# A change to a kernel

A Trainium2 kernel in raw Bass. Each change is traced through the code before it is run; then its result is given, and at the end why.

## The inputs

From the reference program:

~~~python
kernel_name = 'mk_lm_tower_d1_tok_ids1024_r4_21d450'
~~~

The reference program's inputs, by name, type and shape:

~~~text
x: int32 [32, 256]
L0_tok_codebook: float32 [2048, 256]
L0_tok_W1: float32 [256, 1024]
L0_tok_b1: float32 [1024]
L0_tok_W2: float32 [1024, 256]
L0_tok_b2: float32 [256]
L0_attn_q_w: float32 [1024, 256]
L0_attn_k_w: float32 [256, 256]
L0_attn_v_w: float32 [256, 256]
L0_attn_o_w: float32 [256, 1024]
L0_attn_dw_r: float32 [256, 1, 7]
L0_attn_pw_r: float32 [256, 256]
L0_attn_dw_i: float32 [256, 1, 7]
L0_attn_pw_i: float32 [256, 256]
L0_attn_gate_w: float32 [256, 256]
L0_attn_alpha_raw: float32 [1]
L0_ffn_gate_weight: float32 [64, 256]
L0_ffn_e_bias: float32 [64]
L0_ffn_w1: float32 [64, 128, 256]
L0_ffn_w2: float32 [64, 256, 128]
L0_ffn_w3: float32 [64, 128, 256]
L0_ffn_shared_gate: float32 [256, 256]
L0_ffn_shared_up: float32 [256, 256]
L0_ffn_shared_down: float32 [256, 256]
~~~

## The kernel

This version passes the check below. Parts that the changes do not touch are left out, as marked.

~~~python
from contextlib import ExitStack
import numpy as np
import concourse.bass as bass
from concourse import mybir
F32 = mybir.dt.float32
F32R = mybir.dt.float32r
F16 = mybir.dt.float16
I32 = mybir.dt.int32
ALU = mybir.AluOpType
ACT = mybir.ActivationFunctionType
AX = mybir.AxisListType.X
P = 128
B, N, D = 32, 256, 256
T = B * N
TILES = T // P
DH = D // P
# ... lines 17 to 22 left out
TAPS = 7
# ... lines 24 to 26 left out
NH, NKV, HD = 16, 4, 64
GROUPS = TILES // 8
E, TOPK, NG, TG, FF, CAP = 64, 8, 8, 4, 128, 256
# ... lines 30 to 35 left out
CREDIT = 2
# ... lines 37 to 40 left out
class Chain:
    def __init__(self, eng, sem):
        self.eng, self.sem, self.n = eng, sem, 0
    def mark(self, ins):
        ins.then_inc(self.sem, 1)
        self.n += 1
        return self.n
    def reach(self, n):
        self.eng.wait_ge(self.sem, n)
    def link(self, ins):
        self.reach(self.mark(ins))
    def restart(self):
        self.reach(self.n)
        self.eng.sem_clear(self.sem)
# ... lines 55 to 91 left out
    before = (np.arange(NG)[None, :] < np.arange(NG)[:, None]).astype(float)
# ... lines 93 to 102 left out
def build(nc, d, out, sizes):
    ctx = ExitStack()
    with ctx:
        def sb(name, shape, dt=F32):
            return ctx.enter_context(nc.sbuf_tensor(name, shape, dt))
        def sem(name):
            return ctx.enter_context(nc.semaphore(name))
        k = Kept()
        k.dve_chain, k.act_chain, k.pool_chain = sem("dve_chain"), sem("act_chain"), sem("pool_chain")
        k.table = nc.dram_tensor("code_table", [CODES, 2 * D], F32)
        k.token_rows = nc.dram_tensor("token_rows", [T, XW], F32)
        k.z = sb("z", [P, TILES * D])
        k.const = sb("const", [P, sizes["c_f32"]])
        k.idft_high = sb("idft_high", [4 * HIGH, 2, 2, P])
        k.c16 = sb("c16", [P, sizes["c_f16"]], F16)
# ... lines 118 to 129 left out
        k.idx = sb("idx", [P, TILES], I32)
        k.alpha_raw = sb("alpha_raw", [P, 1])
# ... lines 132 to 145 stand in the diff
    def __init__(self, nc, tag):
        self.nc, self.tag, self.ctx = nc, tag, ExitStack()
    def __enter__(self):
        return self
    def __exit__(self, *a):
        return self.ctx.__exit__(*a)
    def sb(self, name, shape, dt=F32):
        return self.ctx.enter_context(self.nc.sbuf_tensor(f"{self.tag}_{name}", shape, dt))
    def bank(self, name, dt=F32):
        return self.ctx.enter_context(self.nc.psum_tensor(f"{self.tag}_ps_{name}", [P, 512], dt))
    def banks(self, name, n):
        return self.ctx.enter_context(self.nc.psum_tensor(f"{self.tag}_ps_{name}", [P, n, 512], F32))
    def sems(self, names):
        return [self.ctx.enter_context(self.nc.semaphore(f"{self.tag}_{n}")) for n in names.split()]
    def block(self):
        return self.ctx.enter_context(self.nc.Block())
def stage_a(nc, d, k):
    with Stage(nc, "a") as st:
        w1_loaded, w2_loaded, c_loaded = st.sems("w1_loaded w2_loaded c_loaded")
        codes_loaded = st.sems("codes0 codes1 codes2 codes3")
        row_stored = st.sems("row_stored0 row_stored1")
        stages = st.sems("up_done gelu_done down_done row_read var_ready rstd_ready row_ready")
        up_done, gelu_done, down_done, row_read, var_ready, rstd_ready, row_ready = stages
        up = [st.bank(f"up{i}") for i in range(2)]
        down = [st.bank(f"down{i}") for i in range(2)]
# ... lines 171 to 184 left out
        def _(sp):
            for s in stages:
                sp.sem_inc(s, CREDIT)
# ... lines 188 to 195 left out
            sp.dma_start(b2, d["tok_b2"].partition_broadcast(P)).then_inc(w2_loaded, 16)
            for g in range(1, 4):
                load_codes(g)
            sp.dma_start(k.const[:, :], d["c_f32"]).then_inc(c_loaded, 16)
            sp.dma_start(k.idft_high[:, :, :, :], d["c_high"].rearrange("p (a b c) -> p a b c", a=2, b=2)
                         ).then_inc(c_loaded, 16)
# ... lines 202 to 207 stand in the diff
                for r in range(4):
                    sp.wait_ge(row_ready, done(g * 4 + r))
                    sp.dma_start(k.table[bass.ds(g * 512 + r * P, P), :], rows[r % 2]).then_inc(row_stored[r % 2], 16)
# ... lines 211 to 213 left out
        def _(pe):
            def body(g):
                for h in range(HC):
                    pe.wait_ge(gelu_done, done(g * HC + (h - 2)))
                    for c in range(DH):
                        mm = nc.tensor.matmul(up[h % 2][:, :], w1[:, c, h * P:(h + 1) * P],
                                              codes_T[:, c, bass.ds(g * 512, 512)], start=c == 0, stop=c == DH - 1)
                    mm.then_inc(up_done, 1)
                for r in range(4):
                    if r == 0:
                        pe.wait_ge(gelu_done, done(g * HC + (HC - 1)))
                        pe.wait_ge(w2_loaded, 16 * 2)
                    pe.wait_ge(row_read, done(g * 4 + (r - 2)))
                    for h in range(HC):
                        mm = nc.tensor.matmul(down[r % 2][:, 0:D], hid[:, h, r * P:(r + 1) * P], w2[:, h, :],
# ... lines 229 to 238 left out
        def _(act):
            act.wait_ge(w1_loaded, 16 * 2)
            with act.Fori(0, 4) as g:
                for h in range(HC):
# ... lines 243 to 245 left out
                    nc.scalar.activation(hid[:, h, :], up[h % 2][:, :], ACT.Gelu_apprx_tanh,
                                         bias=b1[:, h:h + 1]).then_inc(gelu_done, 1)
            act.wait_ge(c_loaded, 16 * 5)
            nc.scalar.activation(k.alpha[:, 0:1], k.alpha_raw[:, :], ACT.Sigmoid)
        @block.gpsimd
        def _(pool):
            pool.wait_ge(c_loaded, 16 * 5)
            with pool.Fori(0, 8) as i:
                for par in range(2):
                    pool.wait_ge(var_ready, done(2 * i + par))
                    pool.sem_inc(k.pool_waited, 1)
                    nc.gpsimd.tensor_tensor(rstd[par], veps[par], k.cols[:, 4:5], ALU.pow).then_inc(rstd_ready, 1)
        @block.vector
        def _(dve):
            ch = Chain(dve, k.dve_chain)
            dve.wait_ge(w2_loaded, 16 * 2)
            with dve.Fori(0, 4) as g:
                for r in range(4):
# ... lines 264 to 266 left out
                    nc.vector.tensor_tensor(row[:, D:2 * D], down[r % 2][:, 0:D], b2, ALU.add).then_inc(row_read, 1)
# ... lines 268 to 273 left out
                                                    ALU.subtract, ALU.mult))
                    nc.vector.tensor_tensor(row[:, D:2 * D], row[:, 0:D], row[:, D:2 * D], ALU.add).then_inc(row_ready, 1)
# ... lines 276 to 291 stand in the diff
        conv = [st.sb(f"conv{i}", [P, DH, 2, 8, HIGH]) for i in range(2)]
        act_in = [st.sb(f"gelu{i}", [P, DH, 2, 2, 4 * HIGH]) for i in range(2)]
# ... lines 294 to 301 left out
        BATCHES, PAIRS = B, B // 2
        @block.sync
# ... lines 304 to 312 stand in the diff
                nc.gpsimd.tensor_copy(tile_idx[slot][:, :], k.idx[:, bass.ds(s * 2, 2)]).then_inc(idx_ready, 1)
                pool.wait_ge(idx_ready, s + 1)
                pool.sem_inc(k.pool_waited, 1)
                for t in range(2):
                    nc.gpsimd.indirect_dma_start(rows[slot][:, t, :], None, k.table[:, :],
                                                 bass.IndirectOffsetOnAxis(ap=tile_idx[slot][:, t:t + 1], axis=0),
                                                 bounds_check=CODES - 1).then_inc(rows_gathered[slot], 16)
            def z_add(s, c):
                pool.wait_ge(summed, done(s))
                pool.sem_inc(k.pool_waited, 1)
                nc.gpsimd.tensor_tensor(k.z[:, bass.ds(s * 2 * D, 2 * D)], k.z[:, bass.ds(s * 2 * D, 2 * D)],
                                        total[c % 4][:, :], ALU.add).then_inc(z_done, 1)
            def free_slot(s):
                pool.wait_ge(dft_done, done(s))
# ... lines 327 to 332 stand in the diff
                free_slot(c)
                gather(c + 4, c)
# ... lines 335 to 344 left out
        def _(pe):
            def spectrum(i, c):
                s, slot = 4 * i + c, c % 4
                pe.wait_ge(rows_gathered[slot], i * 32 + 32 * (c // 4 + 1))
                pe.wait_ge(high_copied, done(s - 1))
# ... lines 350 to 353 left out
                mm.then_inc(dft_done, 1)
            def gate_up(pair):
                pe.wait_ge(low_copied, done(2 * pair + 1))
                pe.wait_ge(gate_ready, done(pair - 1))
                for o in range(DH):
                    for c in range(DH):
                        mean = k.low_T[:, c, bass.ds(pair * 4 * LOWC, 4 * LOWC)].rearrange("p (q n) -> p q n", n=2 * LOW)[:, :, 0]
                        mm = nc.tensor.matmul(gate_ps[:, o * 8:(o + 1) * 8], gate_w[:, c, o * P:(o + 1) * P], mean,
                                              start=c == 0, stop=c == DH - 1)
                mm.then_inc(gate_mm, 1)
            def gate_turn(s, u, pair):
                pe.wait_ge(gate_ready, done(pair))
                pe.wait_ge(gate_copied, done(s - 1))
# ... lines 367 to 371 left out
                mm.then_inc(gate_turned, 1)
            def mixing(s, u, pair, pair_par):
                if u == 0:
                    pe.wait_ge(gelu_done, done(pair))
                pe.wait_ge(mixed_copied, done(s - 2))
                for r in range(2):
                    for c in range(DH):
                        mm = nc.tensor.matmul(mix_ps[0:4 * HIGH, u, r * D:(r + 1) * D], act_in[pair_par][:, c, r, u, :],
                                              pw[:, r, c, :], start=c == 0, stop=c == DH - 1)
                mm.then_inc(mixed, 1)
            def inverse(s, u):
                pe.wait_ge(mixed_copied, done(s))
                pe.wait_ge(summed, done(s - 2))
# ... lines 385 to 388 left out
                mm.then_inc(back_mm, 1)
            def body(i, j, last=PAIRS):
# ... lines 391 to 401 left out
                inverse(s, 0)
# ... lines 403 to 409 stand in the diff
            for c in range(2):
# ... lines 411 to 418 left out
        def _(act):
            def unpack(s, slot, u, pair, pair_par):
                act.wait_ge(dft_done, done(s))
                spec = spec_ps[:, :, 0:2 * SPEC].rearrange("p c (t n) -> p c t n", t=2)
                nc.scalar.activation(k.low_T[:, :, bass.ds(s * 2 * LOWC, 2 * LOWC)].rearrange("p c (t n) -> p c t n", t=2),
                                     spec[:, :, :, 0:LOWC], ACT.Copy).then_inc(low_copied, 1)
                act.wait_ge(conv_done, done(pair - 2))
# ... lines 426 to 429 left out
                ins.then_inc(high_copied, 1)
                nc.scalar.activation(k.z[:, bass.ds(s * 2 * D, 2 * D)].rearrange("p (t n) -> p t n", t=2),
                                     rows[slot][:, :, D:2 * D], ACT.Copy).then_inc(kept, 1)
            def tap0(s, pair, pair_par):
                act.wait_ge(high_copied, done(s))
                act.wait_ge(gelu_done, done(pair - 2))
# ... lines 436 to 440 left out
                last.then_inc(first_tap, 1)
            def gate_fn(pair):
                act.wait_ge(gate_mm, done(pair))
                act.wait_ge(gate_turned, done(2 * pair - 1))
                nc.scalar.activation(spread[:, :, :], gate_ps[:, 0:DH * 8].unsqueeze(2).to_broadcast([P, DH * 8, CHUNK]),
                                     ACT.Tanh, scale=0.5 / CHUNK).then_inc(gate_ready, 1)
            def gate_copy(s, slot, first=False):
                act.wait_ge(gate_turned, done(s))
                if not first:
                    act.wait_ge(summed, done(s - 4))
                nc.scalar.activation(gate[slot][:, :], turn_ps[:, :], ACT.Copy).then_inc(gate_copied, 1)
            def gelu(pair, pair_par, first=False):
                act.wait_ge(conv_done, done(pair))
                if not first:
                    act.wait_ge(mixed, done(pair * 2 - 3))
                nc.scalar.activation(act_in[pair_par][:, :, :, :, :].rearrange("p c r u n -> p (c r u n)"),
                                     conv[pair_par][:, :, :, :, :].rearrange("p c r q l -> p (c r q l)"), ACT.Gelu
                                     ).then_inc(gelu_done, 1)
            def mix_copy(s, u):
                act.wait_ge(mixed, done(s))
                act.wait_ge(back_mm, done(s - 2))
                nc.scalar.activation(mix[u][:, :, :].rearrange("p r n -> p (r n)"), mix_ps[0:4 * HIGH, u, :],
                                     ACT.Copy).then_inc(mixed_copied, 1)
            def body(i, j, last=PAIRS):
# ... lines 465 to 476 left out
                    tap0(s + 5, pair + 2, j % 2)
# ... lines 478 to 484 stand in the diff
                    unpack(2 * pair + u, 2 * pair + u, u, pair, pair)
# ... lines 486 to 497 left out
        def _(dve):
            ch = Chain(dve, k.dve_chain)
            def convolve(pair, par, marks, taps):
                if taps[0] == 1:
                    dve.wait_ge(first_tap, done(pair))
                for tap in taps:
                    for g in range(4):
# ... lines 505 to 508 left out
                        ins = nc.vector.scalar_tensor_tensor(
                            out=acc, in0=high[par][:, c, r, :, :, tap:tap + HIGH].rearrange("p u q l -> p (u q) l"),
                            scalar=dw[:, r, c, tap:tap + 1], in1=acc, op0=ALU.mult, op1=ALU.add)
                        if tap == TAPS - 1 and g == 3:
                            ins.then_inc(conv_done, 1)
                        else:
                            marks[g] = ch.mark(ins)
            def sum_up(s, slot):
                dve.wait_ge(back_mm, done(s))
                dve.wait_ge(gate_copied, done(s))
                if not (isinstance(s, int) and s < 4):
                    dve.wait_ge(z_done, done(s - 4))
                nc.vector.scalar_tensor_tensor(out=total[slot][:, :], in0=gate[slot][:, :], scalar=1.0,
                                               in1=back_ps[:, slot % 2, :], op0=ALU.add, op1=ALU.mult).then_inc(summed, 1)
# ... lines 523 to 529 left out
                    convolve(pair + 1, (j + 1) % 2, marks, (4, 5, 6))
                sum_up(s, 2 * j % 4)
# ... lines 532 to 538 stand in the diff
            ch.restart()
            rounds = PAIRS // 2 - 1
# ... lines 541 to 545 left out
                body(rounds, j, last=2 - j)
            sum_up(BATCHES - 1, 3)
# ... lines 548 to 562 stand in the diff
        v = [st.sb(f"v{i}", [P, NKV * HD]) for i in range(2)]
        prob = st.sb("prob", [P, 4, 4, P])
# ... lines 565 to 569 left out
        vals = st.sb("vals", [P, NH // 2, P])
# ... lines 571 to 573 left out
        INV = 1.0 / float(np.sqrt(HD))
        @block.sync
# ... lines 576 to 585 stand in the diff
                    pool.wait_ge(kv_mm, done(g - 2))
                    pool.sem_inc(k.pool_waited, 1)
                    nc.gpsimd.tensor_copy(rows[par][:, :, :], k.low_T[:, :, bass.ds(g * P, P)]).then_inc(rows_ready, 1)
        @block.tensor
        def _(pe):
            def q_product(g, par):
# ... lines 592 to 594 left out
                for hp in range(NH // 2):
                    for c in range(DH):
                        mm = nc.tensor.matmul(psA[:, hp // 4, hp % 4 * P:(hp % 4 + 1) * P], q_w[:, c, hp * P:(hp + 1) * P],
                                              rows[par][:, c, :], start=c == 0, stop=c == DH - 1)
                mm.then_inc(q_mm, 1)
            def kv_products(g, par):
                pe.wait_ge(out_copied, done(g - 2))
                pe.wait_ge(low_scaled, done(g - 1))
                for j in range(NKV):
                    for c in range(DH):
                        nc.tensor.matmul(psA[:, 2, j * P:(j + 1) * P], k_w[:, c, j * P:(j + 1) * P], rows[par][:, c, :],
                                         start=c == 0, stop=c == DH - 1)
                for c in range(DH):
                    nc.tensor.matmul(psA[:, 3, 0:NKV * HD], rows[par][:, c, :], v_w[:, c, :], start=c == 0, stop=c == DH - 1)
                for c in range(DH):
                    mm = nc.tensor.transpose(psA[:, 3, NKV * HD + c * P:NKV * HD + (c + 1) * P], rows[par][:, c, :], k.ident)
# ... lines 611 to 630 left out
            def values(g, par, more):
# ... lines 632 to 635 left out
                for jj in range(2):
                    for parity in range(2):
                        for half in range(2):
                            j = 2 * jj + half
                            mm = nc.tensor.matmul(psA[parity * HD:(parity + 1) * HD, jj, half * 2 * P:(half + 1) * 2 * P],
                                                  v[par][:, j * HD:(j + 1) * HD],
# ... lines 642 to 644 left out
            def out_product(g):
                pe.wait_ge(values_act, done(g))
                pe.wait_ge(values_dve, done(g))
                for hp in range(NH // 2):
                    mm = nc.tensor.matmul(psA[:, 2, 0:D], vals[:, hp, :], o_w[:, hp, :], start=hp == 0, stop=hp == NH // 2 - 1)
                mm.then_inc(out_mm, 1)
            def body(g, par, more=True):
# ... lines 652 to 655 left out
                    kv_products(g + 1, 1 - par)
                values(g, par, more)
# ... lines 658 to 664 stand in the diff
                    mm = nc.tensor.matmul(psA[:, hp // 4, hp % 4 * P:(hp % 4 + 1) * P], q_w[:, c, hp * P:(hp + 1) * P],
                                          rows[0][:, c, :], start=c == 0, stop=c == DH - 1)
# ... lines 667 to 675 left out
        def _(act):
# ... lines 677 to 680 left out
            def low_scale(g, par):
                act.wait_ge(kv_copied, done(g))
                act.wait_ge(out_copied, done(g - 2))
                nc.scalar.activation(low_rows[par][:, :], psA[:, 3, NKV * HD:], ACT.Copy, scale=k.alpha[:, 0:1]
                                     ).then_inc(low_scaled, 1)
            def exps(g):
                for n in range(4):
                    act.wait_ge(max_ready, done(g * 4 + n))
                    for i in range(4):
                        ins = nc.scalar.activation(prob[:, n, i, :], prob[:, n, i, :], ACT.Exp, scale=INV,
                                                   bias=shift[:, n, i:i + 1], accum_out=rsum[:, n, i:i + 1])
                    ins.then_inc(exp_done, 1)
            def body(g, par, more=True):
# ... lines 694 to 703 left out
                act.wait_ge(out_mm, done(g - 1))
                nc.scalar.activation(vals[:, 0:4, :].rearrange("p h n -> p (h n)"), psA[:, 0, :], ACT.Copy
# ... lines 706 to 711 stand in the diff
                                 ).then_inc(low_scaled, 1)
            exps(0)
# ... lines 714 to 719 left out
        def _(dve):
            ch = Chain(dve, k.dve_chain)
            def kv_copy(g, par):
                dve.wait_ge(kv_mm, done(g))
                nc.vector.tensor_copy(kT[par][:, :, :].rearrange("p j n -> p (j n)"), psA[:, 2, :])
                nc.vector.tensor_copy(v[par][:, :], psA[:, 3, 0:NKV * HD]).then_inc(kv_copied, 1)
# ... lines 726 to 741 left out
            def body(g, par, more=True):
# ... lines 743 to 754 left out
                    row_max(g + 1)
                dve.wait_ge(out_mm, done(g))
# ... lines 757 to 762 stand in the diff
            with dve.Fori(0, GROUPS // 2 - 1) as i:
                for par in range(2):
# ... lines 765 to 769 left out
def stage_d(nc, d, k, out):
    QT = 4
    STEPS = TILES // QT
    QE = QT * E
# ... lines 774 to 780 stand in the diff
                         "counted total_ready up_mm silu_done hidden_ready down_mm out_ready rows_ready pow_done split_done weights_split weighted")
# ... lines 782 to 791 stand in the diff
        xT_hi = [st.sb(f"xT_hi{i}", [P, DH, QT * P], F32R) for i in range(2)]
# ... lines 793 to 808 left out
        sel = st.sb("sel", [P, QE], F16)
        before = st.sb("before", [P, E], F16)
# ... lines 811 to 815 left out
        route_ps, count_ps = st.bank("route"), st.bank("count")
# ... lines 817 to 819 left out
        def _(sp):
            for s in stages:
# ... lines 822 to 831 stand in the diff
                    sp.wait_ge(rows_ready, done(s))
                    sp.wait_ge(x_ready, done(s))
                    sp.dma_start(k.token_rows[bass.ds(s * QT * P, QT * P), :].rearrange("(t p) n -> p t n", p=P),
                                 x[c][:, :, :]).then_inc(rows_stored[c], 16)
                    sp.wait_ge(out_ready, done(s))
                    sp.dma_start(out[bass.ds(s * QT * P, QT * P), :].rearrange("(t p) n -> p t n", p=P),
                                 res[par][:, :, :]).then_inc(out_stored[par], 16)
            for s in rows_stored:
                sp.wait_ge(s, 16 * (ROUNDS + 1))
            for s in out_stored:
# ... lines 842 to 847 stand in the diff
            def norm_factors(s):
                pool.wait_ge(var_ready, done(s))
                pool.sem_inc(k.pool_waited, 1)
                pool.wait_ge(x_ready, done(s - 1))
                pool.sem_inc(k.pool_waited, 1)
# ... lines 853 to 857 left out
                pool.sem_inc(k.pool_waited, 1)
                nc.gpsimd.tensor_tensor(shift[:, :], neg_mean[:, :], rstd[:, :], ALU.mult).then_inc(rstd_ready, 1)
            def split_x(s, par):
                pool.wait_ge(xT_ready, done(s))
                pool.sem_inc(k.pool_waited, 1)
                pool.wait_ge(up_mm, done(2 * s - 3))
                pool.sem_inc(k.pool_waited, 1)
# ... lines 865 to 868 left out
            def weights(s, slot):
                w = x[slot][:, :, D:XW]
                pool.wait_ge(weighted, done(s))
                pool.sem_inc(k.pool_waited, 1)
# ... lines 873 to 875 left out
                nc.gpsimd.tensor_tensor(w, w, winv[:, :].unsqueeze(2).to_broadcast([P, QT, E]), ALU.mult).then_inc(rows_ready, 1)
            def totals(s):
                pool.wait_ge(chosen, done(s))
                pool.sem_inc(k.pool_waited, 1)
                pool.wait_ge(counts_mm, done(s))
                pool.sem_inc(k.pool_waited, 1)
                for t in range(QT - 1):
                    ch.link(nc.gpsimd.tensor_tensor(before[:, :], before[:, :], sel[:, t * E:(t + 1) * E], ALU.add))
                nc.gpsimd.tensor_tensor(before[:, :], before[:, :], sel[:, (QT - 1) * E:QT * E], ALU.add).then_inc(total_ready, 1)
# ... lines 885 to 888 left out
            pool.wait_ge(counts_zeroed, 2)
# ... lines 890 to 909 left out
        def _(pe):
# ... lines 911 to 943 left out
            def down_product(s, par, tiles):
                if tiles[0] == 0:
                    pe.wait_ge(hidden_ready, done(s * 2 + 1))
                for t in tiles:
                    for f in range(2):
                        mm = nc.tensor.matmul(x_ps[:, t // 2, t % 2 * D:(t % 2 + 1) * D], hidden[par][:, f, t * P:(t + 1) * P],
                                              down[:, f, :], start=f == 0, stop=f == 1)
                if tiles[-1] == QT - 1:
                    mm.then_inc(down_mm, 1)
            def count(s):
# ... lines 954 to 956 left out
                for t in range(QT):
                    to = count_ps[:, t * E:(t + 1) * E]
                    nc.tensor.matmul(to, k.ones, before[:, :], start=True, stop=False)
                    for u in range(t):
                        nc.tensor.matmul(to, k.ones, sel[:, u * E:(u + 1) * E], start=False, stop=False)
                    mm = nc.tensor.matmul(to, k.tri, sel[:, t * E:(t + 1) * E], start=False, stop=True)
                mm.then_inc(counts_mm, 1)
            def body(i, c, left=STEPS):
# ... lines 965 to 973 left out
                if left > 1:
# ... lines 975 to 988 stand in the diff
                    body(i, c)
# ... lines 990 to 992 left out
        def _(act):
            def normalise(i, c):
# ... lines 995 to 997 left out
                for t in range(QT):
                    ins = nc.scalar.activation(x[slot][:, t, 0:D], h[slot][:, t, :], ACT.Identity, scale=rstd[:, t:t + 1],
                                               bias=shift[:, t:t + 1])
                ins.then_inc(x_ready, 1)
            def turn_copy(s, par):
                act.wait_ge(turned, done(s))
                act.wait_ge(up_mm, done(2 * s - 3))
                for to in (xT[par], xT_hi[par]):
                    ins = nc.scalar.activation(to[:, :, :].rearrange("p c n -> p (c n)"),
# ... lines 1007 to 1016 left out
            def body(i, c, left=STEPS):
# ... lines 1018 to 1022 left out
                    normalise(i, c + 2)
# ... lines 1024 to 1029 stand in the diff
            for to in (xT[0], xT_hi[0]):
                ins = nc.scalar.activation(to[:, :, :].rearrange("p c n -> p (c n)"),
# ... lines 1032 to 1041 left out
        def _(dve):
# ... lines 1043 to 1045 left out
            def token_norm(s, slot):
                dve.wait_ge(low_mm, done(s))
                dve.wait_ge(rstd_ready, done(s - 1))
                for b in range(2):
                    ch.mark(tt(h[slot][:, 2 * b:2 * b + 2, :].rearrange("p t n -> p (t n)"), low_ps[:, b, :],
                               k.z[:, bass.ds(s * QT * D + b * 2 * D, 2 * D)], ALU.add))
                ch.reach(ch.n)
                for t in range(QT):
                    ins = nc.vector.bn_stats(stats[:, t, :], h[slot][:, t, :])
                    if t == 0:
                        ins.then_inc(h_ready, 1)
                    else:
                        ch.mark(ins)
                ch.reach(ch.n)
                for t in range(QT):
                    ins = nc.vector.bn_aggr(mv[:, t, :], stats[:, t, :])
                ins.then_inc(var_ready, 1)
# ... lines 1063 to 1088 left out
            def choose(s):
                ch.reach(ch.n)
                ch.link(nc.vector.scalar_tensor_tensor(
                    out=biased[:, :].rearrange("p (g e) -> p g e", e=E // NG),
                    in0=l3[:, :].unsqueeze(2).to_broadcast([P, QT * NG, E // NG]), scalar=float(TG),
                    in1=biased[:, :].rearrange("p (g e) -> p g e", e=E // NG), op0=ALU.is_lt, op1=ALU.mult))
                for t in range(QT):
                    ch.mark(nc.vector.max(best[:, t, :], biased[:, t * E:(t + 1) * E]))
                ch.reach(ch.n)
                for t in range(QT):
                    ch.mark(nc.vector.match_replace(taken[:, t * E:(t + 1) * E], best[:, t, :],
                                                    biased[:, t * E:(t + 1) * E], NEG))
# ... lines 1101 to 1115 left out
            def result(i, c):
# ... lines 1117 to 1120 left out
                    ins = tt(res[par][:, 2 * b:2 * b + 2, :].rearrange("p t n -> p (t n)"), x_ps[:, b, :],
                             h[c][:, 2 * b:2 * b + 2, :].rearrange("p t n -> p (t n)"), ALU.add)
# ... lines 1123 to 1129 stand in the diff
            nc.vector.memset(before[:, :], 0.0).then_inc(counts_zeroed, 1)
# ... lines 1131 to 1137 stand in the diff
                    token_norm(s + 2, (c + 2) % ROUND)
                act_mul(s, par, 1)
                rank_groups(s, par)
                choose(s)
                weigh(s, c, par)
                if left > 1:
# ... lines 1144 to 1156 stand in the diff
                for c in range(ROUND):
                    body(i, c)
# ... lines 1159 to 1162 left out
def stage_e(nc, d, k, out):
    PAIRS, LEAD, AHEAD, ROUND = E // 2, 4, 3, 4
    LOOPS = (PAIRS - LEAD) // 2
    with Stage(nc, "e") as st:
        w_loaded = st.sems("w_loaded0 w_loaded1 w_loaded2 w_loaded3")
        gathered = st.sems("gathered0 gathered1 gathered2 gathered3")
        added = st.sems("added0 added1")
        stages = st.sems("indices_ready gi_ready counts_mm counts_copied bounds_ready tile_found picked compared turned xT_ready "
                         "gate_mm up_mm gate_ready hidden_ready down_mm weights_ready scaled")
        (indices_ready, gi_ready, counts_mm, counts_copied, bounds_ready, tile_found, picked, compared, turned, xT_ready,
         gate_mm, up_mm, gate_ready, hidden_ready, down_mm, weights_ready, scaled) = stages
        cts = st.sb("cts", [P, P], F16)
        bounds = st.sb("bounds", [P, 2])
        hot = st.sb("hot", [P, CAP], F16)
# ... lines 1177 to 1196 left out
        def _(sp):
            for s in stages:
                sp.sem_inc(s, CREDIT)
            def load(i, c):
                sp.dma_start(w[c][:, :], d["experts"][bass.ds(ROUND * i + c, 1), :, :].rearrange("a p n -> p (a n)")
                             ).then_inc(w_loaded[c], 16)
# ... lines 1203 to 1209 left out
        def _(pool):
            def gather(i, c):
                s, slot = ROUND * i + c, c % ROUND
                pool.wait_ge(gi_ready, done(s))
                pool.sem_inc(k.pool_waited, 1)
                if not (isinstance(s, int) and s < ROUND):
                    pool.wait_ge(turned, done(s - ROUND))
                    pool.sem_inc(k.pool_waited, 1)
# ... lines 1218 to 1221 left out
            def add(i, c):
                s, par = ROUND * i + c, c % 2
                pool.wait_ge(scaled, done(s))
                pool.sem_inc(k.pool_waited, 1)
                if not (isinstance(s, int) and s == 0):
                    pool.wait_ge(added[1 - par], 64 * i + 32 * ((c + 1) // 2))
                    pool.sem_inc(k.pool_waited, 1)
# ... lines 1229 to 1245 left out
            for s in added:
                pool.wait_ge(s, 32 * (E // 2))
        @block.tensor
        def _(pe):
# ... lines 1250 to 1277 left out
            def expand(i, c):
# ... lines 1279 to 1281 left out
                pe.wait_ge(w_loaded[slot], 16 * i + 16 * (c // ROUND + 1))
# ... lines 1283 to 1314 left out
        def _(act):
# ... lines 1316 to 1328 left out
            def gate_fn(s, par):
                act.wait_ge(gate_mm, done(s))
                act.wait_ge(hidden_ready, done(s - 2))
                nc.scalar.activation(gate[par][:, :], gate_ps[:, 0:CAP], ACT.Silu).then_inc(gate_ready, 1)
# ... lines 1333 to 1363 left out
        def _(dve):
# ... lines 1365 to 1404 left out
            def act_mul(i, c):
                s, par = ROUND * i + c, c % 2
                dve.wait_ge(gate_ready, done(s))
# ... lines 1408 to 1442 left out
def kernel(x, L0_tok_codebook, L0_tok_W1, L0_tok_b1, L0_tok_W2, L0_tok_b2, L0_attn_q_w, L0_attn_k_w, L0_attn_v_w,
# ... lines 1444 to 1454 left out
    dw = _np.stack([a_(L0_attn_dw_r)[:, 0], a_(L0_attn_dw_i)[:, 0]]).reshape(2, DH, P, TAPS).transpose(2, 0, 1, 3)
    k_T = a_(L0_attn_k_w).reshape(NKV, 1, HD, D).repeat(2, 1).reshape(NKV * 2 * HD, D).T
# ... lines 1457 to 1482 left out
~~~

## The check

Each version is built for the chip and then run in the instruction-level simulator with its race detector on. The run must end, and the outputs must be finite and agree with the reference within bounds. A version can fail by a data race, a semaphore race, a deadlock, NaN or inf, wrong values, a read of memory that it has not written, or a refusal by the build. The simulator fills memory that was never written with NaN and refuses most reads of bytes that still belong to an earlier tile.

## Change 1, to the kernel above

~~~diff
--- before.py
+++ after.py
@@ -132,14 +132,28 @@
         k.alpha = sb("alpha", [P, 1])
         k.low_T = sb("low_T", [P, DH, TILES * LOWC])
         k.att = sb("att", [P, GROUPS * D])
-        k.counts = sb("counts", [P, 1 + E * TILES], F16)
+        k.counts = sb("counts", [P, 2 + E * TILES], F16)
         k.gather_idx = sb("gather_idx", [P, E, HALVES], I32)
         k.scatter_idx = sb("scatter_idx", [P, E, HALVES], I32)
         k.zeros = sb("zeros", [P, HALVES * D])[:, :]
         k.trash_zeroed, k.trash_stored, k.pool_waited = sem("trash_zeroed"), sem("trash_stored"), sem("pool_waited")
-        stage_a(nc, d, k)
-        stage_b(nc, d, k)
-        stage_c(nc, d, k)
+        k.b_loaded, k.c_loaded, k.d_loaded = sem("b_loaded"), sem("c_loaded"), sem("d_loaded")
+        k.route = sb("route", [P, DH, E])
+        k.shared = sb("shared", [P, DH, 2 * D])
+        k.down = sb("down", [P, DH, D])
+        k.bias = sb("bias", [P, E])
+        k.o_w = k.counts[:, 0:NH * D].bitcast(F32).rearrange("p (c n) -> p c n", c=NH // 2)
+        with Stage(nc, "cw") as cw:
+            k.q_w = cw.sb("q_w", [P, DH, NH * HD])
+            k.k_w = cw.sb("k_w", [P, DH, NKV * 2 * HD])
+            k.v_w = cw.sb("v_w", [P, DH, NKV * HD])
+            with Stage(nc, "bw") as bw:
+                k.pw = bw.sb("pw", [P, 2, DH, D])
+                k.gate_w = bw.sb("gate_w", [P, DH, D])
+                k.dw = bw.sb("dw", [P, 2, DH, TAPS])
+                stage_a(nc, d, k)
+                stage_b(nc, d, k)
+            stage_c(nc, d, k)
         stage_d(nc, d, k, out)
         stage_e(nc, d, k, out)
 class Stage:
@@ -202,6 +216,9 @@
             sp.dma_start(k.c16[:, :], d["c_f16"]).then_inc(c_loaded, 16)
             sp.dma_start(k.idx[:, :], d["x"]).then_inc(c_loaded, 16)
             sp.dma_start(k.alpha_raw[:, :], d["alpha_raw"].partition_broadcast(P)).then_inc(c_loaded, 16)
+            sp.dma_start(k.pw[:, :, :, :], d["pw_T"].rearrange("r (c p) n -> p r c n", p=P)).then_inc(k.b_loaded, 16)
+            sp.dma_start(k.gate_w[:, :, :], d["gate_wT"].rearrange("(c p) n -> p c n", p=P)).then_inc(k.b_loaded, 16)
+            sp.dma_start(k.dw[:, :, :, :], d["dw"].rearrange("p (r c t) -> p r c t", r=2, c=DH)).then_inc(k.b_loaded, 16)
             for s in row_stored:
                 sp.sem_inc(s, 16)
             with sp.Fori(0, 4) as g:
@@ -276,16 +293,14 @@
                 ch.restart()
 def stage_b(nc, d, k):
     with Stage(nc, "b") as st:
-        w_loaded, pads_zeroed = st.sems("w_loaded pads_zeroed")
+        pads_zeroed, started = st.sems("pads_zeroed started")
         rows_gathered = st.sems("rows_gathered0 rows_gathered1 rows_gathered2 rows_gathered3")
         idx_ready = st.sems("idx_ready")[0]
-        stages = st.sems("dft_done gate_mm gate_turned mixed back_mm low_copied high_copied first_tap gate_ready gate_copied "
-                         "gelu_done mixed_copied conv_done summed z_done kept")
-        (dft_done, gate_mm, gate_turned, mixed, back_mm, low_copied, high_copied, first_tap, gate_ready, gate_copied,
-         gelu_done, mixed_copied, conv_done, summed, z_done, kept) = stages
-        pw = st.sb("pw", [P, 2, DH, D])
-        gate_w = st.sb("gate_w", [P, DH, D])
-        dw = st.sb("dw", [P, 2, DH, TAPS])
+        stages = st.sems("kept dft_done gate_mm gate_turned mixed back_mm low_copied high_copied first_tap gate_ready gate_copied "
+                         "gelu_done mixed_copied conv_done summed z_done")
+        (kept, dft_done, gate_mm, gate_turned, mixed, back_mm, low_copied, high_copied, first_tap, gate_ready, gate_copied,
+         gelu_done, mixed_copied, conv_done, summed, z_done) = stages
+        pw, gate_w, dw = k.pw, k.gate_w, k.dw
         rows = [st.sb(f"rows{i}", [P, 2, 2 * D]) for i in range(4)]
         tile_idx = [st.sb(f"tile_idx{i}", [P, 2], I32) for i in range(4)]
         high = [st.sb(f"high{i}", [P, DH, 2, 2, 4, PAD + HIGH]) for i in range(2)]
@@ -304,9 +319,9 @@
         def _(sp):
             for s in stages:
                 sp.sem_inc(s, CREDIT)
-            sp.dma_start(pw[:, :, :, :], d["pw_T"].rearrange("r (c p) n -> p r c n", p=P)).then_inc(w_loaded, 16)
-            sp.dma_start(gate_w[:, :, :], d["gate_wT"].rearrange("(c p) n -> p c n", p=P)).then_inc(w_loaded, 16)
-            sp.dma_start(dw[:, :, :, :], d["dw"].rearrange("p (r c t) -> p r c t", r=2, c=DH)).then_inc(w_loaded, 16)
+            sp.sem_inc(started, 1)
+            for w, name in ((k.q_w, "q_T"), (k.k_w, "k_T"), (k.v_w, "v_T"), (k.o_w, "o_T")):
+                sp.dma_start(w[:, :, :], d[name].rearrange("(c p) n -> p c n", p=P)).then_inc(k.c_loaded, 16)
         @block.gpsimd
         def _(pool):
             def gather(s, slot):
@@ -327,6 +342,7 @@
                 pool.sem_inc(k.pool_waited, 1)
                 pool.wait_ge(kept, done(s))
                 pool.sem_inc(k.pool_waited, 1)
+            pool.wait_ge(started, 1)
             for c in range(4):
                 gather(c, c)
             for c in range(4):
@@ -403,7 +419,8 @@
                 if last > 1:
                     gate_turn(s + 3, 1, pair + 1)
                 inverse(s + 1, 1)
-            pe.wait_ge(w_loaded, 16 * 3)
+            pe.wait_ge(started, 1)
+            pe.wait_ge(k.b_loaded, 16 * 3)
             for c in range(4):
                 spectrum(0, c)
             gate_up(0)
@@ -478,7 +495,8 @@
                 if last > 1:
                     gate_copy(s + 3, nxt + 1)
                     gelu(pair + 1, (j + 1) % 2)
-            act.wait_ge(w_loaded, 16 * 3)
+            act.wait_ge(started, 1)
+            act.wait_ge(k.b_loaded, 16 * 3)
             act.wait_ge(pads_zeroed, 2)
             for pair in range(2):
                 for u in range(2):
@@ -532,7 +550,8 @@
             for t in range(2):
                 nc.vector.memset(high[t][:, :, :, :, :, 0:PAD].rearrange("p c r u q l -> p (c r u q) l"), 0.0
                                  ).then_inc(pads_zeroed, 1)
-            dve.wait_ge(w_loaded, 16 * 3)
+            dve.wait_ge(started, 1)
+            dve.wait_ge(k.b_loaded, 16 * 3)
             convolve(0, 0, [0] * 4, range(1, TAPS))
             for j in range(2):
                 body(0, j)
@@ -548,15 +567,12 @@
             ch.restart()
 def stage_c(nc, d, k):
     with Stage(nc, "c") as st:
-        w_loaded = st.sems("w_loaded")[0]
+        started = st.sems("started")[0]
         stages = st.sems("rows_ready q_mm kv_mm q_copied kv_copied scores_mm biased max_ready exp_done normed turned "
                          "turned_act turned_dve values_mm values_act values_dve out_mm out_copied low_scaled")
         (rows_ready, q_mm, kv_mm, q_copied, kv_copied, scores_mm, biased, max_ready, exp_done, normed, turned,
          turned_act, turned_dve, values_mm, values_act, values_dve, out_mm, out_copied, low_scaled) = stages
-        q_w = st.sb("q_w", [P, DH, NH * HD])
-        k_w = st.sb("k_w", [P, DH, NKV * 2 * HD])
-        v_w = st.sb("v_w", [P, DH, NKV * HD])
-        o_w = st.sb("o_w", [P, NH // 2, D])
+        q_w, k_w, v_w, o_w = k.q_w, k.k_w, k.v_w, k.o_w
         rows = [st.sb(f"rows{i}", [P, DH, P]) for i in range(2)]
         qT = [st.sb(f"qT{i}", [P, NH // 2, P]) for i in range(2)]
         kT = [st.sb(f"kT{i}", [P, NKV, P]) for i in range(2)]
@@ -576,10 +592,13 @@
         def _(sp):
             for s in stages:
                 sp.sem_inc(s, CREDIT)
-            for w, name in ((q_w, "q_T"), (k_w, "k_T"), (v_w, "v_T"), (o_w, "o_T")):
-                sp.dma_start(w[:, :, :], d[name].rearrange("(c p) n -> p c n", p=P)).then_inc(w_loaded, 16)
+            sp.sem_inc(started, 1)
+            for w, name in ((k.route, "route_T"), (k.shared, "shared_T"), (k.down, "down_T")):
+                sp.dma_start(w[:, :, :], d[name].rearrange("(c p) n -> p c n", p=P)).then_inc(k.d_loaded, 16)
+            sp.dma_start(k.bias[:, :], d["e_bias"].partition_broadcast(P)).then_inc(k.d_loaded, 16)
         @block.gpsimd
         def _(pool):
+            pool.wait_ge(started, 1)
             with pool.Fori(0, GROUPS // 2) as i:
                 for par in range(2):
                     g = 2 * i + par
@@ -658,7 +677,8 @@
                 if more:
                     scores(g + 1, 1 - par)
                 out_product(g)
-            pe.wait_ge(w_loaded, 16 * 4)
+            pe.wait_ge(started, 1)
+            pe.wait_ge(k.c_loaded, 16 * 4)
             pe.wait_ge(rows_ready, done(0))
             for hp in range(NH // 2):
                 for c in range(DH):
@@ -706,6 +726,7 @@
                                      ).then_inc(values_act, 1)
                 if more:
                     exps(g + 1)
+            act.wait_ge(started, 1)
             q_copy(0, 0)
             act.wait_ge(kv_copied, done(0))
             nc.scalar.activation(low_rows[0][:, :], psA[:, 3, NKV * HD:], ACT.Copy, scale=k.alpha[:, 0:1]
@@ -757,6 +778,7 @@
                 dve.wait_ge(low_scaled, done(g))
                 nc.vector.scalar_tensor_tensor(out=k.att[:, bass.ds(g * D, D)], in0=psA[:, 2, 0:D], scalar=k.alpha[:, 0:1],
                                                in1=low_rows[par][:, :], op0=ALU.mult, op1=ALU.subtract).then_inc(out_copied, 1)
+            dve.wait_ge(started, 1)
             kv_copy(0, 0)
             row_max(0)
             ch.restart()
@@ -774,7 +796,7 @@
     ROUND = 4
     ROUNDS = STEPS // ROUND
     with Stage(nc, "d") as st:
-        w_loaded, counts_zeroed = st.sems("w_loaded counts_zeroed")
+        counts_zeroed, started = st.sems("counts_zeroed started")
         rows_stored = st.sems("rows_stored0 rows_stored1 rows_stored2 rows_stored3")
         out_stored = st.sems("out_stored0 out_stored1")
         stages = st.sems("low_mm h_ready var_ready rstd_ready x_ready turned xT_ready route_mm scores_ready chosen counts_mm "
@@ -782,10 +804,7 @@
         (low_mm, h_ready, var_ready, rstd_ready, x_ready, turned, xT_ready, route_mm, scores_ready, chosen, counts_mm,
          counted, total_ready, up_mm, silu_done, hidden_ready, down_mm, out_ready, rows_ready, pow_done,
          split_done, weights_split, weighted) = stages
-        route = st.sb("route", [P, DH, E])
-        shared = st.sb("shared", [P, DH, 2 * D])
-        down = st.sb("down", [P, DH, D])
-        bias = st.sb("bias", [P, E])
+        route, shared, down, bias = k.route, k.shared, k.down, k.bias
         h = [st.sb(f"h{i}", [P, QT, D]) for i in range(ROUND)]
         x = [st.sb(f"x{i}", [P, QT, XW]) for i in range(ROUND)]
         xT = [st.sb(f"xT{i}", [P, DH, QT * P]) for i in range(2)]
@@ -822,10 +841,7 @@
                 sp.sem_inc(s, CREDIT)
             for s in rows_stored + out_stored:
                 sp.sem_inc(s, 16)
-            sp.dma_start(route[:, :, :], d["route_T"].rearrange("(c p) n -> p c n", p=P)).then_inc(w_loaded, 16)
-            sp.dma_start(shared[:, :, :], d["shared_T"].rearrange("(c p) n -> p c n", p=P)).then_inc(w_loaded, 16)
-            sp.dma_start(down[:, :, :], d["down_T"].rearrange("(c p) n -> p c n", p=P)).then_inc(w_loaded, 16)
-            sp.dma_start(bias[:, :], d["e_bias"].partition_broadcast(P)).then_inc(w_loaded, 16)
+            sp.sem_inc(started, 1)
             with sp.Fori(0, ROUNDS) as i:
                 for c in range(ROUND):
                     s, par = ROUND * i + c, c % 2
@@ -842,6 +858,7 @@
                 sp.wait_ge(s, 16 * (STEPS // 2 + 1))
         @block.gpsimd
         def _(pool):
+            pool.wait_ge(started, 1)
             pool.wait_ge(k.trash_zeroed, 1)
             pool.dma_start(out[T:T + CAP, :].rearrange("(t p) n -> p t n", p=P),
                            k.zeros.rearrange("p (t n) -> p t n", t=HALVES)).then_inc(k.trash_stored, 16)
@@ -975,14 +992,15 @@
                     up(s + 1, nxt, 0)
                 down_product(s, par, (2, 3))
                 count(s)
-            pe.wait_ge(w_loaded, 16 * 4)
-            pe.wait_ge(counts_zeroed, 2)
-            pe.wait_ge(weights_split, 2 + CREDIT)
+            pe.wait_ge(started, 1)
+            pe.wait_ge(k.d_loaded, 16 * 4)
             low_bins(0, 0)
             low_bins(0, 1)
             turn(0, 0)
             routing(0, 0)
+            pe.wait_ge(weights_split, 2 + CREDIT)
             up(0, 0, 0)
+            pe.wait_ge(counts_zeroed, 2)
             low_bins(0, 2)
             with pe.Fori(0, ROUNDS - 1) as i:
                 for c in range(ROUND):
@@ -1024,6 +1042,7 @@
                 if left > 1:
                     score(s + 1, nxt)
                     silu_fn(s + 1, 0)
+            act.wait_ge(started, 1)
             normalise(0, 0)
             normalise(0, 1)
             act.wait_ge(turned, done(0))
@@ -1123,7 +1142,7 @@
                 ins.then_inc(out_ready, 1)
             def count(s):
                 dve.wait_ge(counts_mm, done(s))
-                to = k.counts[:, 1:].rearrange("p (e t) -> p t e", e=E)[:, bass.ds(s * QT, QT), :]
+                to = k.counts[:, 1:1 + E * TILES].rearrange("p (e t) -> p t e", e=E)[:, bass.ds(s * QT, QT), :]
                 nc.vector.tensor_scalar(to, count_ps[:, 0:QE].rearrange("p (t e) -> p t e", t=QT), COUNT_MAX, None, ALU.min
                                         ).then_inc(counted, 1)
             ch.link(nc.vector.memset(k.zeros, 0.0))
@@ -1131,7 +1150,8 @@
             nc.vector.memset(k.counts[:, 0:1], 0.0).then_inc(counts_zeroed, 1)
             nc.vector.memset(l3[:, :], 0.0).then_inc(k.trash_zeroed, 1)
             ch.restart()
-            dve.wait_ge(w_loaded, 16 * 4)
+            dve.wait_ge(started, 1)
+            dve.wait_ge(k.d_loaded, 16 * 4)
             def body(i, c, left=STEPS):
                 s, par = ROUND * i + c, c % 2
                 if left > 2:
@@ -1144,13 +1164,13 @@
                     act_mul(s + 1, 1 - par, 0)
                 result(i, c)
                 count(s)
+            token_norm(0, 0)
+            token_norm(1, 1)
             flat = [q[:, :, :].rearrange("p c n -> p (c n)") for q in (shared, shared_hi, shared_lo)]
             nc.vector.tensor_copy(flat[1], flat[0]).then_inc(weights_split, 1)
             dve.wait_ge(weights_split, 1 + CREDIT)
             tt(flat[2], flat[0], shared_hi[:, :, :].bitcast(F32).rearrange("p c n -> p (c n)"), ALU.subtract
                ).then_inc(weights_split, 1)
-            token_norm(0, 0)
-            token_norm(1, 1)
             act_mul(0, 0, 0)
             ch.restart()
             with dve.Fori(0, ROUNDS - 1) as i:
~~~

### Trace

1. Hunks in order.
 - build: `k.counts` grows from 1+4096 to 2+4096 F16 columns; semaphores `k.b_loaded`, `k.c_loaded`, `k.d_loaded` are added; `k.route/shared/down/bias` become permanent; `k.o_w` aliases `k.counts`; `cw` holds q/k/v weights, and nested `bw` holds pw, gate_w, dw.
 - stage_a: three DMAs are added onto `k.b_loaded`.
 - stage_b: `w_loaded` goes, `started` comes, and `kept` moves to the front of the list; SP loads q/k/v/o onto `k.c_loaded`; pool, PE, ACT and DVE wait on `started`, and the last three also on `k.b_loaded` ≥ 48.
 - stage_c: the same pattern, with SP loading route/shared/down/bias onto `k.d_loaded`; PE waits on `k.c_loaded` ≥ 64.
 - stage_d: the loads go; `started` is added; PE's waits on `weights_split` and `counts_zeroed` move later; the slice in `count` is bounded; DVE runs two `token_norm` calls before the weight split.

2. Alias shape. `k.counts[:, 0:NH * D].bitcast(F32)`: 16*256 = 4096 F16 columns are 8192 bytes, or 2048 F32, and `c=NH // 2` gives [P, 8, 256]. The old `o_w` was [P, 8, 256]. The row is now 4098 F16 = 8196 bytes, a whole number of F32, so the partition step is 2049 F32. The Trainium skill's SBUF page asks for a start at a multiple of the element size; the slice starts at column 0, and the I32 tensors of the passing code were allocated right after a `counts` of 8194 bytes, which indicates that the allocator aligns. The matmul operand `o_w[:, hp, :]` is 256 contiguous F32. Legal.

3. Does the wider `counts` break `rearrange("p (e t) -> p t e", e=E)`? Columns 1 to 4097 exclusive are 4096 = 64*64. The bounded slice resolves it. Column 4097 is never written; no printed line reads it. Readers in stage_e are left out.

4. Does `o_w` overlap live counts? The o_T DMA is issued in stage_b and finishes before PE passes `pe.wait_ge(k.c_loaded, 16 * 4)` in stage_c (4 DMAs of 16 each). The readers are the matmuls of `out_product`. The first counts write is stage_d's DVE `memset(k.counts[:, 0:1], 0.0)`, ahead of `started`. Is it after the last `out_product(7)`? Stage_c's DVE body ends on `dve.wait_ge(out_mm, done(g))` for every g, and `out_mm` rides on the last of the eight matmuls. The skill's tensor page has matmuls finishing in program order, so DVE itself has waited for the read. Closed, without needing a stage barrier.

5. Early loads against scoped memory. pw, gate_w and dw live in `bw`, entered before stage_a and left after stage_b, so stage_a's own tensors sit elsewhere. `k.b_loaded` receives 3*16 = 48; the waits ask for 48, so only all three together satisfy them. The users are PE (pw, gate_w), ACT (`tap0`, taps) and DVE (`dw[:, r, c, tap:tap + 1]`); each has the wait. Pool's printed lines use none. q/k/v live in `cw` until stage_c ends; their only printed readers are PE's. Route, shared, down and bias are permanent, loaded by four DMAs = 64 on `k.d_loaded`, and both PE and DVE wait for 64. No DMA can land in freed memory, because PE waited on each of these semaphores before its scope closes.

6. Credits. SP runs `sem_inc(s, CREDIT)` for every stage semaphore. The old DMA wait made these visible to PE, ACT and DVE in stage_b, to PE in stage_c, and to PE and DVE in stage_d; its removal would let a wait meet its count from differently ordered increments. `sp.sem_inc(started, 1)` follows the credits on SP. Each consumer's first wait on a credited semaphore is examined. Stage_b: pool waits `started` before `gather(0,0)`; PE before `spectrum`; ACT before `unpack`; DVE memsets with `pads_zeroed` (no credit) and then waits `started`. Stage_c: pool ahead of the loop, PE ahead of `rows_ready`, ACT ahead of `q_copy`, DVE ahead of `kv_copy`. Stage_d: pool, PE, ACT and DVE likewise; DVE's early memsets use the chain, `counts_zeroed` and `trash_zeroed`, none credited. `weights_split` is credited, and its increments come after `started`. The reorder of `kept` is matched in the tuple: 16 names each side, `kept` first in both.

7. Stage_d order: does DVE's `token_norm` before the split deadlock with PE? PE: `started`, `d_loaded`, `low_bins(0,0)`, which leads to `low_mm` = 1+2. DVE `token_norm(0,0)` waits `low_mm` done(0), then raises `h_ready` and `var_ready`. Pool `norm_factors(0)` raises `rstd_ready`; ACT `normalise(0,0)` raises `x_ready`. PE goes on to `low_bins(0,1)`, which allows DVE `token_norm(1,1)`, needing `rstd_ready` done(0) from pool. PE `turn(0,0)` needs `x_ready` from ACT; `routing(0,0)` needs the turned copy from ACT. None of these asks for the split. Then PE sits at `weights_split` ≥ 4; DVE, past `token_norm(1,1)`, performs two increments on top of credit 2, reaching 4. PE proceeds to `up(0,0,0)`, and DVE `act_mul(0,0,0)` follows `up`. Had the waits stayed at the front with the norms first, PE would wait on DVE and DVE on `low_mm`; the move of the PE wait removes that cycle.

8. Does a PE read escape the moved waits? `shared_hi` and `shared_lo` feed `up`, still behind the wait. `routing` uses `route` by its name; its lines are left out, and the removed load of `route` is covered by `d_loaded`. `counts_zeroed` covers `before`, read by `count(s)`, called only in the body, after the new wait. The value 2 is met by two memsets before DVE's `started`. Closed.

9. DVE neighbours: the split copy now follows `token_norm(1,1)`, with disjoint buffers; `dve.wait_ge(weights_split, 1 + CREDIT)` still separates write from read. `flat[0]` reads `shared` after `d_loaded`. `ch.restart()` reaches all marks before it clears.

10. Space. Permanent growth: 512+4096+2048+256+2 = 6914 bytes. Stage_a gains also 14336 + 6256; stage_b gains 14336; stage_c trades o_w's 8192 away; stage_e gains 6914. The sizes of const and several stage tensors are left out, so a total cannot be formed. Three net semaphores are added in the base scope.

11. Reuse of PSUM across stages: does PE starting earlier in stage_d meet stage_c readers? The former waits included `counts_zeroed` from DVE, but nothing from ACT. DVE's final `scalar_tensor_tensor` of stage_c reads `psA`, and PE's printed stage_c lines do not wait for it at the end. The stage separation rests on the exit of `nc.Block()`. The transition itself is not altered.

12. Weighing. The riskiest new access is the DVE write of `k.counts` over `o_w`, closed by `dve.wait_ge(out_mm, done(g))`; next is the reordered stage_d opening, which runs through by hand. What remains is the unseen space total and stage_e's use of `k.counts`. The forecast is that it passes.

Verdict before the run: it passes the check (chance of passing: 80 in 100).

### Result

The version passed the check.

## Why change 1 passed

A near version failed with a semaphore race:

~~~text
SemaphoreRace: DVE (I-1533) waits for semaphore $146 b_z_done >= 2, which can be met by SP (I-495) (incremented it to 2) and also by Pool (I-626) (incremented it to 3), Pool (I-660) (incremented it to 4), Pool (I-696) (incremented it to 5): on hardware the wait may pass after either.
~~~

From that version to this one (the hunks that bear on the fault; 12 others are left out):

~~~diff
--- before.py
+++ after.py
@@ -294,5 +294,5 @@
 def stage_b(nc, d, k):
     with Stage(nc, "b") as st:
-        pads_zeroed = st.sems("pads_zeroed")[0]
+        pads_zeroed, started = st.sems("pads_zeroed started")
         rows_gathered = st.sems("rows_gathered0 rows_gathered1 rows_gathered2 rows_gathered3")
         idx_ready = st.sems("idx_ready")[0]
@@ -320,4 +320,5 @@
             for s in stages:
                 sp.sem_inc(s, CREDIT)
+            sp.sem_inc(started, 1)
             for w, name in ((k.q_w, "q_T"), (k.k_w, "k_T"), (k.v_w, "v_T"), (k.o_w, "o_T")):
                 sp.dma_start(w[:, :, :], d[name].rearrange("(c p) n -> p c n", p=P)).then_inc(k.c_loaded, 16)
@@ -342,4 +343,5 @@
                 pool.wait_ge(kept, done(s))
                 pool.sem_inc(k.pool_waited, 1)
+            pool.wait_ge(started, 1)
             for c in range(4):
                 gather(c, c)
@@ -418,4 +420,5 @@
                     gate_turn(s + 3, 1, pair + 1)
                 inverse(s + 1, 1)
+            pe.wait_ge(started, 1)
             pe.wait_ge(k.b_loaded, 16 * 3)
             for c in range(4):
@@ -493,4 +496,5 @@
                     gate_copy(s + 3, nxt + 1)
                     gelu(pair + 1, (j + 1) % 2)
+            act.wait_ge(started, 1)
             act.wait_ge(k.b_loaded, 16 * 3)
             act.wait_ge(pads_zeroed, 2)
@@ -547,4 +551,5 @@
                 nc.vector.memset(high[t][:, :, :, :, :, 0:PAD].rearrange("p c r u q l -> p (c r u q) l"), 0.0
                                  ).then_inc(pads_zeroed, 1)
+            dve.wait_ge(started, 1)
             dve.wait_ge(k.b_loaded, 16 * 3)
             convolve(0, 0, [0] * 4, range(1, TAPS))
~~~

The weak place is the start of each stage. SP gives every stage semaphore `CREDIT` = 2 by `sp.sem_inc(s, CREDIT)`. In the kernel before the change, stage_b's weight DMAs stood after those credits on SP, and `w_loaded, 16 * 3` therefore also told PE, ACT and DVE that the credits were in. The change moves the loads to stage_a under `k.b_loaded`, whose increments say nothing about stage_b's credits.

The near version lacks `started`. Its message names DVE waiting for `b_z_done >= 2`: SP's credit brings the count to 2, and three Pool increments are listed as able to meet the wait as well. No wait ordered those Pool increments after SP's credit or after DVE's wait.

Here `sp.sem_inc(started, 1)` follows the credit loop on SP, and `dve.wait_ge(started, 1)` precedes `convolve(0, 0, ...)`, thus every `sum_up`. Pool, PE and ACT have the same wait before their printed uses of credited semaphores. Stages c and d repeat the pattern; that they would have failed alone is not run.

The deciding rule, from the message: increments that a wait does not count, but that can meet it as well, must be ordered after the wait or after the increments that the wait counts.

On a chip. No chip run of this version is shown, and a pass in the simulator leaves that open.

The trace in hindsight. The forecast was right. Step 6 decided it: the removed DMA wait had carried the credits, and `started` replaces it.

Step 10's figures hold. Its 6914 is 512 + 4096 + 2048 + 256 + 2. The net is three semaphores, because in stages b, c and d `started` takes the place of `w_loaded`. Stage_c gives up only o_w's 8192, because q_w, k_w and v_w stay allocated in `cw` until stage_c ends.

Step 2's alignment argument guesses at the allocator; steps 3, 10 and 11 rest partly on left-out lines or on block exits. The pass settles, for the simulator, the space total, the alias of `k.counts` and the stage_d opening.

To carry over. When a weight load is moved out of a stage, check whether its wait also ordered the stage's semaphore credits, and that the increments which other engines make on a credited semaphore are still ordered after the credits on SP, or after the waits that count only those credits.
